# A change to a kernel

A Trainium2 kernel in Tile for eight cores. Each change is traced through the code before it is run; then its result is given, and at the end why.

## The inputs

From the reference program:

~~~python
kernel_name = 'mk_prb_d1_jaxref_r8_f12407'
~~~

The reference program's inputs, by name, type and shape, before any split over the cores:

~~~text
L0_attn_x: bfloat16 [16, 256, 128]
L0_attn_a_log: bfloat16 [128, 16]
L0_attn_b: bfloat16 [128, 16]
L0_attn_c: bfloat16 [128, 16]
L0_attn_dt_w: bfloat16 [128, 128]
L0_attn_dt_b: bfloat16 [128]
L0_attn_conv_w: bfloat16 [128, 1, 3]
L0_attn_conv_b: bfloat16 [128]
L0_ffn_ln_g: bfloat16 [128]
L0_ffn_ln_b: bfloat16 [128]
L0_ffn_Wq: bfloat16 [128, 1024]
L0_ffn_Wk: bfloat16 [128, 1024]
L0_ffn_Wv: bfloat16 [128, 1024]
L0_ffn_q_scale: bfloat16 [16, 1, 64]
L0_ffn_k_scale: bfloat16 [16, 1, 64]
L0_ffn_Wo: bfloat16 [1024, 128]
L0_ffn_gate_w: bfloat16 [128, 8]
L0_ffn_gate_b: bfloat16 [8]
L0_ffn_w1: bfloat16 [8, 128, 512]
L0_ffn_b1: bfloat16 [8, 512]
L0_ffn_w2: bfloat16 [8, 512, 128]
L0_ffn_b2: bfloat16 [8, 128]
~~~

## The kernel

This version passes the check below. Parts that the changes do not touch are left out, as marked.

~~~python
import concourse.bass as bass
import concourse.tile as tile
from concourse import mybir
F32 = mybir.dt.float32
BF16 = mybir.dt.bfloat16
ACT = mybir.ActivationFunctionType
ALU = mybir.AluOpType
AX = mybir.AxisListType
NB = 4
HP = 8
NE = 8
FK = 4
DS = 16
LIMIT = 60.0
NSA = 5
def input_shard_spec():
    return {"L0_attn_x": (("core_a", "core_b", "hbm"), None, None)}
def kernel(tc, ins, outs):
    nc = tc.nc
    out = outs[0]
    x = ins["L0_attn_x"]
    P = 128
    with (
        tc.sbuf_pool(name="const", bufs=1) as cp,
        tc.sbuf_pool(name="work", bufs=2) as wp,
        tc.psum_pool(name="psS", bufs=2) as psS,
        tc.psum_pool(name="psM", bufs=3) as psM,
        tc.psum_pool(name="psY", bufs=1) as psY,
    ):
        def ct(name, shape, dt=BF16):
            return cp.tile(shape, dt, name=name)
        def pm(name, shape, dt=F32):
            return psM.tile(shape, dt, name=name, tag="mm")
        def after(later, *earlier):
            for e in earlier:
                tc.add_manual_dep(later.ins, e.ins.name, mybir.DependencyInfo(
                    mybir.DependencyClass.NoSync, mybir.DependencyReason.DATA), reason="order on one engine")
        nc.scalar.preload_act_table_set("natural_log_exp_and_others")
        x_sb = ct("x_sb", [P, NB, P])
        nc.sync.dma_start(out=x_sb[:], in_=x.rearrange("b (h p) d -> p (b h) d", p=P))
# ... lines 41 to 56 left out
        for i, n in enumerate(["L0_attn_a_log", "L0_attn_b", "L0_attn_c"]):
            nc.sync.dma_start(out=abc[:, i, :], in_=ins[n][:, :])
        qk8 = ct("qk8", [HP, 2, P])
        nc.sync.dma_start(out=qk8[:, 0, :], in_=ins["L0_ffn_q_scale"].rearrange("(k h) o d -> k (h o d)", h=2))
        nc.sync.dma_start(out=qk8[:, 1, :], in_=ins["L0_ffn_k_scale"].rearrange("(k h) o d -> k (h o d)", h=2))
        ident = ct("ident", [P, P])
        nc.gpsimd.memset(ident[:], 0.0)
        nc.gpsimd.affine_select(out=ident[:], in_=ident[:], compare_op=ALU.not_equal, fill=1.0, base=0,
                                pattern=[[-1, P]], channel_multiplier=1)
        wz = ct("wz", [P, 512])
        nc.vector.memset(wz[:], 0.0)
        wps = pm("wps", [P, 512])
        for i in range(13):
            nc.tensor.matmul(out=wps[:], lhsT=wz[:, 0:P], rhs=wz[:], start=True, stop=True)
        eps = ct("eps", [P, 3], F32)
        nc.vector.memset(eps[:, 0:1], 1e-5)
        nc.vector.memset(eps[:, 1:2], 1e-10)
        nc.vector.memset(eps[:, 2:3], 1e-12)
        xnT = ct("xnT", [P, 2, 258])
        nc.gpsimd.memset(xnT[:, :, 0:258:257], 0.0)
        blk = ct("blk", [P, 64])
        nc.gpsimd.memset(blk[:], 0.0)
        for half in range(2):
            nc.gpsimd.memset(blk[64 * half:64 * half + 64, 32 + half:33 + half], 1.0)
        def stats(src, mv, js, tag):
            for j in js:
                st = wp.tile([P, 6], F32, name="st" + tag, bufs=4)
                nc.vector.bn_stats(out=st[:], in_=src[:, j, :])
                nc.vector.bn_aggr(out=mv[:, j, :], in_=st[:])
        def rsqrt(dst, src, scale, bias):
            nc.scalar.activation(out=dst, in_=src, func=ACT.Ln, scale=scale, bias=bias)
            nc.scalar.activation(out=dst, in_=dst, func=ACT.Exp, scale=-0.5)
        mv = ct("mv", [P, NB, 2], F32)
        stats(x_sb, mv, range(NB), "a")
        r2 = ct("r2", [P, NB], F32)
        rsqrt(r2[:], mv[:, :, 1], 1.0 + 1e-5, eps[:, 1:2])
        r1 = ct("r1", [P, NB], F32)
        rsqrt(r1[:], mv[:, :, 1], 1.0, eps[:, 0:1])
        gbf = ct("gbf", [P, 4], F32)
        nc.scalar.copy(out=gbf[:, 0:2], in_=cols[:, 0:2])
        hn = ct("hn", [P, NB, P])
        xn = ct("xn", [P, NB, P])
        hT = ct("hT", [P, NB * P])
        tp = pm("tp", [P, NB, P], BF16)
        for j in range(NB):
            nc.vector.tensor_scalar(out=hn[:, j, :], in0=x_sb[:, j, :], scalar1=mv[:, j, 0:1], scalar2=r2[:, j:j + 1],
                                    op0=ALU.subtract, op1=ALU.mult)
            tr = nc.tensor.transpose(tp[:, j, :], hn[:, j, :], ident[:])
        for j in range(4):
            after(nc.tensor.matmul(out=wps[:], lhsT=wz[:, 0:P], rhs=wz[:], start=True, stop=True), tr)
        rbc = ct("rbc", [P, HP, 2, 512])
        GR = ((0, 1, 2, 3), (4, 5, 6, 7))
        raw = ct("raw", [P, HP, 2, 512])
        va = ct("va", [P, NB, 16, 65])
        pqs, sqs, sss, pvs = {}, {}, {}, {}
        last_rbc = [None]
        def project(hp):
            pq = pqs[hp] = psS.tile([P, 2, 512], F32, name="S", tag="S")
            for qk, w in enumerate((wq, wk)):
                nc.tensor.matmul(out=pq[:, qk, :], lhsT=w[:, hp * P:(hp + 1) * P], rhs=hT[:], start=True, stop=True)
        def keep(hp):
            if hp == 5:
                nc.vector.tensor_copy(out=raw[:, hp], in_=pqs[hp][:])
            else:
                nc.scalar.copy(out=raw[:, hp], in_=pqs[hp][:])
        def square(hp):
            sq = sqs[hp] = wp.tile([P, 2, 512], BF16, name="sq", bufs=4)
            if hp == 4:
                for qk in range(2):
                    nc.gpsimd.tensor_tensor(out=sq[:, qk, :], in0=raw[:, hp, qk, :], in1=raw[:, hp, qk, :], op=ALU.mult)
            else:
                nc.vector.tensor_tensor(out=sq[:], in0=raw[:, hp], in1=raw[:, hp], op=ALU.mult)
        def sums(g, hps):
            if g not in sss:
                sss[g] = pm("ss", [P, 512])
            for hp in hps:
                for qk in range(2):
                    c = 32 * (2 * (hp % 2) + qk)
                    m = 32 - 2 * (hp // 2)
                    nc.tensor.matmul(out=sss[g][c:c + 32, :], lhsT=blk[:, m:m + 32], rhs=sqs[hp][:, qk, :],
                                     start=(hp < GR[g][0] + 2), stop=(hp >= GR[g][-1] - 1), tile_position=(0, c))
        def norms(g):
            rl = wp.tile([P, 512], F32, name="rl")
            rn = wp.tile([P, 512], BF16, name="rn")
            nc.scalar.activation(out=rl[:], in_=sss[g][:], func=ACT.Ln, bias=eps[:, 2:3])
            nc.scalar.activation(out=rn[:], in_=rl[:], func=ACT.Exp, scale=-0.5)
            for hp in GR[g]:
                for qk in range(2):
                    r0 = 32 * (2 * (hp % 2) + qk) + 2 * (hp // 2)
                    last_rbc[0] = nc.sync.dma_start(out=rbc[:, hp, qk, :], in_=rn[r0:r0 + 2, :].unsqueeze(1).broadcast_to([2, 64, 512]))
        def values(k):
            pv = pvs[k] = psS.tile([P, 2, 512], F32, name="S", tag="S")
            for half in range(2):
                nc.tensor.matmul(out=pv[:, half, :], lhsT=hT[:, k * P:(k + 1) * P],
                                 rhs=wv[:, half * 512:(half + 1) * 512], start=True, stop=True)
        def keep_values(k):
            src = pvs[k][:].rearrange("p a (h d) -> p (a h) d", d=64)
            if k % 2:
                nc.scalar.copy(out=va[:, k, :, 0:64], in_=src)
            else:
                nc.vector.tensor_copy(out=va[:, k, :, 0:64], in_=src)
        qT = raw[:, :, 0, :]
        kT = raw[:, :, 1, :]
        def normed(hp):
            nc.vector.scalar_tensor_tensor(out=qT[:, hp, :], in0=qT[:, hp, :], scalar=ccol[:, hp:hp + 1],
                                           in1=rbc[:, hp, 0, :], op0=ALU.mult, op1=ALU.mult)
            nc.vector.tensor_tensor(out=kT[:, hp, :], in0=kT[:, hp, :], in1=rbc[:, hp, 1, :], op=ALU.mult)
        c8 = ct("c8", [HP, P])
# ... lines 165 to 169 left out
        dt_ = ct("dt_", [P, 512], F32)
        u = ct("u", [P, 512], F32)
        sp = ct("sp", [P, DS], F32)
        spm = ct("spm", [P, DS], F32)
        wbc = ct("wbc", [P, DS], F32)
        dg = ct("dg", [P, DS, P])
        def dgs(a, b):
            for d in range(a, b):
                nc.gpsimd.tensor_scalar(out=dg[:, d, :], in0=ident[:], scalar1=wbc[:, d:d + 1], scalar2=None, op0=ALU.mult)
        ET = mybir.EngineType
        with tc.manual_schedule(engines={ET.PE, ET.Activation, ET.DVE, ET.Pool}):
# ... lines 181 to 261 left out
            keep_values(3)
        def late(*a, **k):
            after(nc.sync.dma_start(*a, **k), last_rbc[0])
        x_pj = ct("x_pj", [P, NB, P])
        late(out=x_pj[:], in_=x.rearrange("b (q j) d -> (b q) j d", j=NB))
        lnb_bc = ct("lnb_bc", [P, P])
        late(out=lnb_bc[:], in_=ins["L0_ffn_ln_b"][:].unsqueeze(0).broadcast_to([P, P]))
        wo = ct("wo", [P, HP, P])
# ... lines 270 to 274 left out
        b1t = ct("b1t", [NE, 512])
# ... lines 276 to 278 left out
        w1 = ct("w1", [P, NE, 512])
        w2 = ct("w2", [P, NE, FK, P])
        for e in range(0, NE, 4):
            late(out=w1[:, e:e + 4, :], in_=ins["L0_ffn_w1"][e:e + 4].rearrange("e d f -> d e f"))
            late(out=w2[:, e:e + 4], in_=ins["L0_ffn_w2"][e:e + 4].rearrange("e (p k) d -> p e k d", k=FK))
        lng_bc = ct("lng_bc", [P, P])
        late(out=lng_bc[:], in_=ins["L0_ffn_ln_g"][:].unsqueeze(0).broadcast_to([P, P]))
        o_sb = ct("o_sb", [P, NB, 1024])
        oT = ct("oT", [P, HP, 512])
        wop = None
        last_wo = [None]
        def wo_acc(hp):
            for j in range(NB):
                last_wo[0] = nc.tensor.matmul(out=wop[j // 2][:, j % 2, :], lhsT=oT[:, hp, j:512:NB], rhs=wo[:, hp, :],
                                 start=(hp == 0 and j % 2 == 0), stop=(hp == HP - 1), skip_group_check=True)
        pTs = {}
        def probs(hp, b):
            S = psS.tile([P, 2, 512], F32, name="S", tag="S")
            t0 = b * 256
            for h in range(2):
                s = slice(64 * h, 64 * h + 64)
                nc.tensor.matmul(out=S[:, h, 0:256], lhsT=kT[s, hp, t0:t0 + 128], rhs=qT[s, hp, t0:t0 + 256],
                                 start=True, stop=True)
                nc.tensor.matmul(out=S[:, h, 256:384], lhsT=kT[s, hp, t0 + 128:t0 + 256],
                                 rhs=qT[s, hp, t0 + 128:t0 + 256], start=True, stop=True)
            pT = pTs[hp, b] = wp.tile([P, 2, 384], BF16, name="pT", bufs=6)
            nc.scalar.activation(out=pT[:], in_=S[:, :, 0:384], func=ACT.Exp)
            v = pT[:].rearrange("p h (n c) -> p h n c", c=128)[:, :, 0:3:2, :]
            nc.gpsimd.affine_select(out=v, in_=v, compare_op=ALU.is_ge, fill=0.0, base=0,
                                    pattern=[[0, 2], [0, 2], [1, 128]], channel_multiplier=-1)
        def heads_out(hp, b):
            pT = pTs.pop((hp, b))
            av = pm("av", [P, 2, 2, 65])
            for h in range(2):
                hh = 2 * hp + h
                nc.tensor.matmul(out=av[:, 0, h, :], lhsT=pT[:, h, 0:128], rhs=va[:, 2 * b, hh, :], start=True, stop=True)
                nc.tensor.matmul(out=av[:, 1, h, :], lhsT=pT[:, h, 128:256], rhs=va[:, 2 * b, hh, :], start=True, stop=False)
                nc.tensor.matmul(out=av[:, 1, h, :], lhsT=pT[:, h, 256:384], rhs=va[:, 2 * b + 1, hh, :], start=False, stop=True)
            rc = wp.tile([P, 2, 2, 1], F32, name="rc", bufs=3)
            nc.vector.reciprocal(out=rc[:], in_=av[:, :, :, 64:65])
            ov = o_sb[:, 2 * b:2 * b + 2, hp * P:(hp + 1) * P].rearrange("p n (h d) -> p n h d", h=2)
            nc.vector.tensor_tensor(out=ov, in0=av[:, :, :, 0:64], in1=rc[:].broadcast_to([P, 2, 2, 64]), op=ALU.mult)
        def flip(hp):
            to = pm("to", [P, 4, P], BF16)
            for k in range(NB):
                nc.tensor.transpose(to[:, k, :], o_sb[:, k, hp * P:(hp + 1) * P], ident[:])
            if hp % 2:
                nc.scalar.copy(out=oT[:, hp, :], in_=to[:].rearrange("p k c -> p (k c)"))
            else:
                nc.vector.tensor_copy(out=oT[:, hp, :], in_=to[:].rearrange("p k c -> p (k c)"))
        for t in range(HP + 3):
            if t >= 3:
                hp = t - 3
                flip(hp)
                if hp == HP - 2:
                    wop = [psS.tile([P, 4, 256], F32, name="S", tag="S")[:, 0].rearrange("p (j c) -> p j c", j=2) for i in range(2)]
                    for i in range(hp):
                        wo_acc(i)
                if wop is not None:
                    wo_acc(hp)
            if 0 <= t - 2 < HP:
                heads_out(t - 2, 0)
                heads_out(t - 2, 1)
            if 0 <= t - 1 < HP:
                probs(t - 1, 0)
                probs(t - 1, 1)
            if 0 < t < HP:
                normed(t)
        yacc = psY.tile([P, NB, P], F32, name="yacc", tag="y")
        nc.tensor.matmul(out=yacc[:].rearrange("p k c -> p (k c)"), lhsT=ident[:],
                         rhs=x_pj[:].rearrange("p k c -> p (k c)"), start=True, stop=False, skip_group_check=True)
        nc.tensor.matmul(out=yacc[:], lhsT=ident[:], rhs=lnb_bc[:].unsqueeze(1).broadcast_to([P, NB, P]),
                         start=False, stop=False, skip_group_check=True)
        dA = ct("dA", [P, DS, 512], F32)
        dAs = [nc.scalar.activation(out=dA[:, d, :], in_=dt_[:], func=ACT.Exp, scale=sp[:, d:d + 1]) for d in range(DS)]
        s_ds = {}
        def scan(d):
            s_ds[d] = wp.tile([P, 512], BF16, name="s_d", bufs=8)
            return nc.vector.tensor_tensor_scan(out=s_ds[d][:], data0=dA[:, d, :], data1=u[:], initial=0.0,
                                                op0=ALU.mult, op1=ALU.add)
        def collect(d):
            for j in range(NB):
                nc.tensor.matmul(out=yacc[:, j, :], lhsT=s_ds[d][:, j:512:NB], rhs=dg[:, d, :], start=False,
                                 stop=(d == DS - 1), skip_group_check=True)
        for d in range(NSA):
            scan(d)
            collect(d)
        b1ps = pm("b1ps", [P, FK, NE], BF16)
        for f in range(FK):
            nc.tensor.transpose(b1ps[:, f, :], b1t[:, f:512:FK], ident[0:NE, 0:NE])
        b1c = ct("b1c", [P, FK, NE], F32)
        nc.vector.tensor_copy(out=b1c[:], in_=b1ps[:])
        cm = ct("cm", [HP, 1])
        nc.vector.tensor_reduce(out=cm[:], in_=c8[:], axis=AX.X, op=ALU.max, apply_absolute_value=True)
        cmp_ = pm("cmp_", [1, HP], BF16)
        nc.tensor.transpose(cmp_[:], cm[:], ident[0:HP, 0:HP])
        cmx = ct("cmx", [1, 1], F32)
        nc.vector.tensor_reduce(out=cmx[:], in_=cmp_[:], axis=AX.X, op=ALU.max)
        flag = ct("flag", [1, 1], mybir.dt.int32)
        nc.vector.tensor_scalar(out=flag[:], in0=cmx[:], scalar1=LIMIT, scalar2=None, op0=ALU.is_gt)
        wps = pm("wps", [P, 512])
        def warm(n, *behind):
            for _ in range(n):
                after(nc.tensor.matmul(out=wps[:], lhsT=wz[:, 0:P], rhs=wz[:], start=True, stop=True), *behind)
        warm(9, last_wo[0])
        mv2 = ct("mv2", [P, NB, 2], F32)
        for i in range(2):
            for j in range(2):
                st = wp.tile([P, 6], F32, name="stb", bufs=4)
                nc.vector.bn_stats(out=st[:], in_=wop[i][:, j, :])
                nc.vector.bn_aggr(out=mv2[:, 2 * i + j, :], in_=st[:])
        r3 = ct("r3", [P, NB], F32)
        nc.scalar.activation(out=r3[:], in_=mv2[:, :, 1], func=ACT.Ln, bias=eps[:, 0:1])
        nc.scalar.activation(out=r3[:], in_=r3[:], func=ACT.Exp, scale=-0.5)
        mr = ct("mr", [P, NB, 1], F32)
        nc.vector.scalar_tensor_tensor(out=mr[:], in0=mv2[:, :, 0:1], scalar=-1.0, in1=r3[:].unsqueeze(2), op0=ALU.mult, op1=ALU.mult)
        h2n = [ct(f"h2n{j}", [P, P]) for j in range(NB)]
        tp3 = pm("tp3", [P, NB, P], BF16)
        for j in (0, 2, 1, 3):
            if j < 2:
                nc.vector.tensor_scalar(out=h2n[j][:], in0=wop[0][:, j, :], scalar1=mv2[:, j, 0:1], scalar2=r3[:, j:j + 1],
                                        op0=ALU.subtract, op1=ALU.mult)
            else:
                last_ln = nc.scalar.activation(out=h2n[j][:], in_=wop[1][:, j - 2, :], func=ACT.Identity, scale=r3[:, j:j + 1], bias=mr[:, j, :])
            tr = nc.tensor.transpose(tp3[:, j, :], h2n[j][:], ident[:])
        table = nc.scalar.preload_act_table_set("gelu_apprx_tanh_and_others")
        after(table, last_ln, *dAs)
        warm(3, tr)
        h2T = ct("h2T", [P, 512])
        nc.vector.tensor_scalar(out=h2T[:], in0=tp3[:].rearrange("p k c -> p (k c)"), scalar1=gbf[:, 0:1], scalar2=gbf[:, 1:2],
                                op0=ALU.mult, op1=ALU.add)
        with tc.manual_schedule(engines={mybir.EngineType.PE}):
            banks = [psS.tile([P, 2, 512], F32, name="S", tag="S") for _ in range(2)]
            bank = [banks[i // 2][:, i % 2, :] for i in range(4)]
            hid, po, mos, gelus = {}, {}, {}, []
            def up(i):
                nc.tensor.matmul(out=bank[i % 4], lhsT=w1[:, i // FK, i % FK:512:FK], rhs=h2T[:], start=True, stop=True)
            def gelu(i):
                e, f = divmod(i, FK)
                if f == 0:
                    hid[e] = wp.tile([P, FK, 512], BF16, name="hid")
                gelus.append(nc.scalar.activation(out=hid[e][:, f, :], in_=bank[i % 4], func=ACT.Gelu_apprx_tanh, bias=b1c[:, f, e:e + 1]))
                after(gelus[-1], table)
            def down(i):
                e, f = divmod(i, FK)
                if f == 0:
                    po[e] = pm("po", [P, NB, P])
                for j in range(NB):
                    nc.tensor.matmul(out=po[e][:, j, :], lhsT=hid[e][:, f, j * P:(j + 1) * P], rhs=w2[:, e, f, :],
                                     start=(f == 0 and j == 0), stop=(f == FK - 1), skip_group_check=True)
            up(0)
            up(1)
            gp = pm("gp", [P, NB, NE])
            for j in range(NB):
                nc.tensor.matmul(out=gp[:, j, :], lhsT=h2T[:, j * P:(j + 1) * P], rhs=gw[:], start=True, stop=True)
            up(2)
            gm = ct("gm", [P, NB, 1], F32)
            gs = ct("gs", [P, NB, NE], F32)
            nc.vector.tensor_tensor(out=gs[:], in0=gp[:], in1=gb[:].unsqueeze(1).broadcast_to([P, NB, NE]), op=ALU.add)
            nc.vector.tensor_reduce(out=gm[:], in_=gs[:], axis=AX.X, op=ALU.max)
            nc.vector.tensor_tensor(out=gs[:], in0=gs[:], in1=gm[:].broadcast_to([P, NB, NE]), op=ALU.subtract)
            gexp = nc.scalar.activation(out=gs[:], in_=gs[:], func=ACT.Tanh, scale=0.5)
            after(gexp, table)
            gden = ct("gden", [P, NB, NE], F32)
            nc.vector.tensor_scalar(out=gden[:], in0=gs[:], scalar1=-1.0, scalar2=1.0, op0=ALU.mult, op1=ALU.add)
            nc.vector.reciprocal(out=gden[:], in_=gden[:])
            nc.vector.scalar_tensor_tensor(out=gs[:], in0=gs[:], scalar=1.0, in1=gden[:], op0=ALU.add, op1=ALU.mult)
            nc.vector.tensor_reduce(out=gm[:], in_=gs[:], axis=AX.X, op=ALU.add)
            nc.vector.reciprocal(out=gm[:], in_=gm[:])
            nc.vector.tensor_tensor(out=gs[:], in0=gs[:], in1=gm[:].broadcast_to([P, NB, NE]), op=ALU.mult)
            gsb = ct("gsb", [P, NB, NE])
            gate_done = nc.vector.tensor_copy(out=gsb[:], in_=gs[:])
            acc = [ct(f"acc{i}", [P, NB, P], F32) for i in range(2)]
            fin = ct("fin", [P, NB, P], F32)
            late_scans = list(range(NSA, DS))
            when = {min(NE * FK - 1, int(6 + 2.5 * n)): d for n, d in enumerate(late_scans)}
            for i in range(NE * FK + 1):
                if i < NE * FK:
                    gelu(i)
                if i + 3 < NE * FK:
                    up(i + 3)
                if i >= 1:
                    down(i - 1)
                    e, f = divmod(i - 1, FK)
                    if f == FK - 1:
                        if e == NE - 1:
                            for j in range(NB):
                                nc.vector.scalar_tensor_tensor(out=fin[:, j, :], in0=po[e][:, j, :], scalar=gs[:, j, e:e + 1],
                                                               in1=acc[(e - 1) % 2][:, j, :], op0=ALU.mult, op1=ALU.add)
                        elif e == 0:
                            mo = wp.tile([P, NB, P], F32, name="mo")
                            nc.vector.tensor_tensor(out=mo[:], in0=po[e][:], in1=gs[:, :, e:e + 1].broadcast_to([P, NB, P]), op=ALU.mult)
                            mo0 = mo
                        else:
                            mo = wp.tile([P, NB, P], F32, name="mo")
                            nc.vector.tensor_tensor(out=mo[:], in0=po[e][:], in1=gs[:, :, e:e + 1].broadcast_to([P, NB, P]), op=ALU.mult)
                            nc.gpsimd.tensor_tensor(out=acc[e % 2][:], in0=acc[(e - 1) % 2][:], in1=mo[:], op=ALU.add)
                if i == 6:
                    gtp = pm("gtp", [NE, NB, P], BF16)
                    for j in range(NB):
                        nc.tensor.transpose(gtp[:, j, :], gsb[:, j, :], ident[:])
                    gsT = ct("gsT", [NE, NB, P])
                    nc.vector.tensor_copy(out=gsT[:], in_=gtp[:])
                if i == 7:
                    b2s = pm("b2s", [P, NB, P])
                    for j in range(NB):
                        nc.tensor.matmul(out=b2s[:, j, :], lhsT=gsT[:, j, :], rhs=b2t[:], start=True, stop=True)
                    nc.vector.tensor_tensor(out=acc[0][:], in0=b2s[:], in1=mo0[:], op=ALU.add)
                if i in (1, 4, 6, 9, 11, 14, 16, 18, 21, 23, 25) and late_scans:
                    after(scan(late_scans.pop(0)), gate_done)
                if i in when:
                    collect(when[i])
        table = nc.scalar.preload_act_table_set("abs_reciprocal_sqrt_and_small")
        after(table, *gelus)
        mv3 = ct("mv3", [P, NB, 2], F32)
        r4 = ct("r4", [P, NB], F32)
        res = [ct(f"res{i}", [P, 2 * P]) for i in range(2)]
        every = [ct(f"every{i}", [P, 8, 2 * P]) for i in range(2)]
        def last_sum(table):
            for i in range(2):
                js = (2 * i, 2 * i + 1)
# ... lines 500 to 510 left out
        ov = out.rearrange("(r b) (q j) d -> (b q) r j d", r=8, j=NB)
        def gather():
            with tc.collective(replica_groups=[list(range(8))], shared_outs=[e[:] for e in every], sems=2) as cc:
                for i in range(2):
                    cc.remote_dma_broadcast_einops(every[i][:], res[i][:], remote_sem=cc.sems[i], repeat="R p f -> S p R f")
                for i in range(2):
                    cc.wait_inc(cc.sems[i], 16, acquire=[every[i][:]])
            for i in range(2):
                for h in range(2):
                    nc.sync.dma_start(out=ov[:, 4 * h:4 * h + 4, 2 * i:2 * i + 2, :],
                                      in_=every[i][:].rearrange("p r (j d) -> p r j d", j=2)[:, 4 * h:4 * h + 4])
        gather()
        def again():
            for hp in range(HP):
                for b in range(2):
                    t0 = b * 256
                    S = psS.tile([P, 2, 512], F32, name="S", tag="S")
# ... lines 528 to 543 left out
                    rm = wp.tile([P, 4, 1], F32, name="rm")
# ... lines 545 to 555 left out
                    nc.vector.tensor_copy(out=ps, in_=pt[:])
                    av = pm("av", [P, 2, 2, 64])
                    for h in range(2):
                        hh = 2 * hp + h
                        nc.tensor.matmul(out=av[:, 0, h, :], lhsT=ps[:, h, 0, :], rhs=va[:, 2 * b, hh, 0:64], start=True, stop=True)
                        nc.tensor.matmul(out=av[:, 1, h, :], lhsT=ps[:, h, 1, :], rhs=va[:, 2 * b, hh, 0:64], start=True, stop=False)
                        nc.tensor.matmul(out=av[:, 1, h, :], lhsT=ps[:, h, 2, :], rhs=va[:, 2 * b + 1, hh, 0:64], start=False, stop=True)
                    nc.vector.tensor_copy(out=o_sb[:, 2 * b:2 * b + 2, hp * P:(hp + 1) * P],
                                          in_=av[:].rearrange("p n h d -> p n (h d)"))
                flip(hp)
            wo2 = pm("wo2", [P, NB, P])
            for hp in range(HP):
                for j in range(NB):
                    nc.tensor.matmul(out=wo2[:, j, :], lhsT=oT[:, hp, j:512:NB], rhs=wo[:, hp, :],
                                     start=(hp == 0 and j == 0), stop=(hp == HP - 1), skip_group_check=True)
            stats(wo2, mv2, range(NB), "d")
            rsqrt(r3[:], mv2[:, :, 1], 1.0, eps[:, 0:1])
            tp4 = pm("tp4", [P, NB, P], BF16)
            for j in range(NB):
                nc.vector.tensor_scalar(out=h2n[j][:], in0=wo2[:, j, :], scalar1=mv2[:, j, 0:1], scalar2=r3[:, j:j + 1],
                                        op0=ALU.subtract, op1=ALU.mult)
                nc.tensor.transpose(tp4[:, j, :], h2n[j][:], ident[:])
            nc.vector.tensor_scalar(out=h2T[:], in0=tp4[:].rearrange("p k c -> p (k c)"), scalar1=gbf[:, 0:1], scalar2=gbf[:, 1:2],
# ... lines 579 to 598 left out
            for e in range(NE):
                hd = wp.tile([P, FK, 512], BF16, name="hid")
                for f in range(FK):
                    up2 = psS.tile([P, 2, 512], F32, name="S", tag="S")
# ... lines 603 to 618 left out
~~~

## The check

Each version is built for the chip and then run in the instruction-level simulator with its race detector on. The run must end, and the outputs must be finite and agree with the reference within bounds. A version can fail by a data race, a semaphore race, a deadlock, NaN or inf, wrong values, a read of memory that it has not written, or a refusal by the build. The simulator fills memory that was never written with NaN and refuses most reads of bytes that still belong to an earlier tile. Tile gives a tile its slot at its first write; tiles of one tag take their slots in the order in which the code first writes them, while other ready work may be reordered; a deadlock over slots is found when the kernel is built.

## Change 1, to the kernel above

~~~diff
--- before.py
+++ after.py
@@ -12,7 +12,6 @@
 FK = 4
 DS = 16
 LIMIT = 60.0
-NSA = 5
 def input_shard_spec():
     return {"L0_attn_x": (("core_a", "core_b", "hbm"), None, None)}
 def kernel(tc, ins, outs):
@@ -24,13 +23,16 @@
         tc.sbuf_pool(name="const", bufs=1) as cp,
         tc.sbuf_pool(name="work", bufs=2) as wp,
         tc.psum_pool(name="psS", bufs=2) as psS,
-        tc.psum_pool(name="psM", bufs=3) as psM,
+        tc.psum_pool(name="psM", bufs=2) as psM,
+        tc.psum_pool(name="psX", bufs=1) as psX,
         tc.psum_pool(name="psY", bufs=1) as psY,
     ):
         def ct(name, shape, dt=BF16):
             return cp.tile(shape, dt, name=name)
         def pm(name, shape, dt=F32):
             return psM.tile(shape, dt, name=name, tag="mm")
+        def px(name, shape, dt=F32):
+            return psX.tile(shape, dt, name=name, tag="x")
         def after(later, *earlier):
             for e in earlier:
                 tc.add_manual_dep(later.ins, e.ins.name, mybir.DependencyInfo(
@@ -65,8 +67,8 @@
                                 pattern=[[-1, P]], channel_multiplier=1)
         wz = ct("wz", [P, 512])
         nc.vector.memset(wz[:], 0.0)
-        wps = pm("wps", [P, 512])
-        for i in range(13):
+        wps = px("wps", [P, 512])
+        for i in range(11):
             nc.tensor.matmul(out=wps[:], lhsT=wz[:, 0:P], rhs=wz[:], start=True, stop=True)
         eps = ct("eps", [P, 3], F32)
         nc.vector.memset(eps[:, 0:1], 1e-5)
@@ -84,14 +86,14 @@
                 nc.vector.bn_stats(out=st[:], in_=src[:, j, :])
                 nc.vector.bn_aggr(out=mv[:, j, :], in_=st[:])
         def rsqrt(dst, src, scale, bias):
-            nc.scalar.activation(out=dst, in_=src, func=ACT.Ln, scale=scale, bias=bias)
-            nc.scalar.activation(out=dst, in_=dst, func=ACT.Exp, scale=-0.5)
+            return (nc.scalar.activation(out=dst, in_=src, func=ACT.Ln, scale=scale, bias=bias),
+                    nc.scalar.activation(out=dst, in_=dst, func=ACT.Exp, scale=-0.5))
         mv = ct("mv", [P, NB, 2], F32)
         stats(x_sb, mv, range(NB), "a")
         r2 = ct("r2", [P, NB], F32)
-        rsqrt(r2[:], mv[:, :, 1], 1.0 + 1e-5, eps[:, 1:2])
+        r2_done = rsqrt(r2[:], mv[:, :, 1], 1.0 + 1e-5, eps[:, 1:2])[1]
         r1 = ct("r1", [P, NB], F32)
-        rsqrt(r1[:], mv[:, :, 1], 1.0, eps[:, 0:1])
+        after(rsqrt(r1[:], mv[:, :, 1], 1.0, eps[:, 0:1])[0], r2_done)
         gbf = ct("gbf", [P, 4], F32)
         nc.scalar.copy(out=gbf[:, 0:2], in_=cols[:, 0:2])
         hn = ct("hn", [P, NB, P])
@@ -128,7 +130,7 @@
                 nc.vector.tensor_tensor(out=sq[:], in0=raw[:, hp], in1=raw[:, hp], op=ALU.mult)
         def sums(g, hps):
             if g not in sss:
-                sss[g] = pm("ss", [P, 512])
+                sss[g] = px("ss", [P, 512])
             for hp in hps:
                 for qk in range(2):
                     c = 32 * (2 * (hp % 2) + qk)
@@ -285,73 +287,54 @@
         late(out=lng_bc[:], in_=ins["L0_ffn_ln_g"][:].unsqueeze(0).broadcast_to([P, P]))
         o_sb = ct("o_sb", [P, NB, 1024])
         oT = ct("oT", [P, HP, 512])
-        wop = None
-        last_wo = [None]
-        def wo_acc(hp):
-            for j in range(NB):
-                last_wo[0] = nc.tensor.matmul(out=wop[j // 2][:, j % 2, :], lhsT=oT[:, hp, j:512:NB], rhs=wo[:, hp, :],
-                                 start=(hp == 0 and j % 2 == 0), stop=(hp == HP - 1), skip_group_check=True)
-        pTs = {}
-        def probs(hp, b):
-            S = psS.tile([P, 2, 512], F32, name="S", tag="S")
+        dA = ct("dA", [P, DS, 512], F32)
+        def logits(u):
+            hp, b = divmod(u, 2)
+            S = Ss[u] = psS.tile([P, 2, 512], F32, name="S", tag="S")
             t0 = b * 256
-            for h in range(2):
-                s = slice(64 * h, 64 * h + 64)
-                nc.tensor.matmul(out=S[:, h, 0:256], lhsT=kT[s, hp, t0:t0 + 128], rhs=qT[s, hp, t0:t0 + 256],
-                                 start=True, stop=True)
-                nc.tensor.matmul(out=S[:, h, 256:384], lhsT=kT[s, hp, t0 + 128:t0 + 256],
-                                 rhs=qT[s, hp, t0 + 128:t0 + 256], start=True, stop=True)
-            pT = pTs[hp, b] = wp.tile([P, 2, 384], BF16, name="pT", bufs=6)
-            nc.scalar.activation(out=pT[:], in_=S[:, :, 0:384], func=ACT.Exp)
-            v = pT[:].rearrange("p h (n c) -> p h n c", c=128)[:, :, 0:3:2, :]
+            for c, k, w in ((0, 0, 256), (256, 128, 128)):
+                for h in range(2):
+                    s = slice(64 * h, 64 * h + 64)
+                    nc.tensor.matmul(out=S[:, h, c:c + w], lhsT=kT[s, hp, t0 + k:t0 + k + 128],
+                                     rhs=qT[s, hp, t0 + k:t0 + k + w], start=True, stop=True)
+        def probs(u):
+            pT = pTs[u] = wp.tile([P, 2, 384], BF16, name="pT", bufs=6)
+            nc.scalar.activation(out=pT[:], in_=Ss.pop(u)[:, :, 0:384], func=ACT.Exp)
+        def causal(u):
+            v = pTs[u][:].rearrange("p h (n c) -> p h n c", c=128)[:, :, 0:3:2, :]
             nc.gpsimd.affine_select(out=v, in_=v, compare_op=ALU.is_ge, fill=0.0, base=0,
                                     pattern=[[0, 2], [0, 2], [1, 128]], channel_multiplier=-1)
-        def heads_out(hp, b):
-            pT = pTs.pop((hp, b))
-            av = pm("av", [P, 2, 2, 65])
+        def heads_out(u):
+            hp, b = divmod(u, 2)
+            pT = pTs.pop(u)
+            av = avs[u] = pm("av", [P, 2, 2, 65])
             for h in range(2):
                 hh = 2 * hp + h
                 nc.tensor.matmul(out=av[:, 0, h, :], lhsT=pT[:, h, 0:128], rhs=va[:, 2 * b, hh, :], start=True, stop=True)
                 nc.tensor.matmul(out=av[:, 1, h, :], lhsT=pT[:, h, 128:256], rhs=va[:, 2 * b, hh, :], start=True, stop=False)
                 nc.tensor.matmul(out=av[:, 1, h, :], lhsT=pT[:, h, 256:384], rhs=va[:, 2 * b + 1, hh, :], start=False, stop=True)
+        def heads_norm(u):
+            hp, b = divmod(u, 2)
+            av = avs.pop(u)
             rc = wp.tile([P, 2, 2, 1], F32, name="rc", bufs=3)
             nc.vector.reciprocal(out=rc[:], in_=av[:, :, :, 64:65])
             ov = o_sb[:, 2 * b:2 * b + 2, hp * P:(hp + 1) * P].rearrange("p n (h d) -> p n h d", h=2)
             nc.vector.tensor_tensor(out=ov, in0=av[:, :, :, 0:64], in1=rc[:].broadcast_to([P, 2, 2, 64]), op=ALU.mult)
         def flip(hp):
-            to = pm("to", [P, 4, P], BF16)
+            to = tos[hp] = pm("to", [P, 4, P], BF16)
             for k in range(NB):
                 nc.tensor.transpose(to[:, k, :], o_sb[:, k, hp * P:(hp + 1) * P], ident[:])
-            if hp % 2:
-                nc.scalar.copy(out=oT[:, hp, :], in_=to[:].rearrange("p k c -> p (k c)"))
-            else:
-                nc.vector.tensor_copy(out=oT[:, hp, :], in_=to[:].rearrange("p k c -> p (k c)"))
-        for t in range(HP + 3):
-            if t >= 3:
-                hp = t - 3
-                flip(hp)
-                if hp == HP - 2:
-                    wop = [psS.tile([P, 4, 256], F32, name="S", tag="S")[:, 0].rearrange("p (j c) -> p j c", j=2) for i in range(2)]
-                    for i in range(hp):
-                        wo_acc(i)
-                if wop is not None:
-                    wo_acc(hp)
-            if 0 <= t - 2 < HP:
-                heads_out(t - 2, 0)
-                heads_out(t - 2, 1)
-            if 0 <= t - 1 < HP:
-                probs(t - 1, 0)
-                probs(t - 1, 1)
-            if 0 < t < HP:
-                normed(t)
+        def keep_flip(hp):
+            nc.vector.tensor_copy(out=oT[:, hp, :], in_=tos.pop(hp)[:].rearrange("p k c -> p (k c)"))
+        Ss, pTs, avs, tos, s_ds = {}, {}, {}, {}, {}
+        wop = px("wop", [P, NB, P])
         yacc = psY.tile([P, NB, P], F32, name="yacc", tag="y")
-        nc.tensor.matmul(out=yacc[:].rearrange("p k c -> p (k c)"), lhsT=ident[:],
-                         rhs=x_pj[:].rearrange("p k c -> p (k c)"), start=True, stop=False, skip_group_check=True)
-        nc.tensor.matmul(out=yacc[:], lhsT=ident[:], rhs=lnb_bc[:].unsqueeze(1).broadcast_to([P, NB, P]),
-                         start=False, stop=False, skip_group_check=True)
-        dA = ct("dA", [P, DS, 512], F32)
-        dAs = [nc.scalar.activation(out=dA[:, d, :], in_=dt_[:], func=ACT.Exp, scale=sp[:, d:d + 1]) for d in range(DS)]
-        s_ds = {}
+        def wo_acc(hp):
+            for j in range(NB):
+                nc.tensor.matmul(out=wop[:, j, :], lhsT=oT[:, hp, j:512:NB], rhs=wo[:, hp, :],
+                                 start=(hp == 0 and j == 0), stop=(hp == HP - 1), skip_group_check=True)
+        def decay(d):
+            nc.scalar.activation(out=dA[:, d, :], in_=dt_[:], func=ACT.Exp, scale=sp[:, d:d + 1])
         def scan(d):
             s_ds[d] = wp.tile([P, 512], BF16, name="s_d", bufs=8)
             return nc.vector.tensor_tensor_scan(out=s_ds[d][:], data0=dA[:, d, :], data1=u[:], initial=0.0,
@@ -360,53 +343,79 @@
             for j in range(NB):
                 nc.tensor.matmul(out=yacc[:, j, :], lhsT=s_ds[d][:, j:512:NB], rhs=dg[:, d, :], start=False,
                                  stop=(d == DS - 1), skip_group_check=True)
-        for d in range(NSA):
-            scan(d)
-            collect(d)
-        b1ps = pm("b1ps", [P, FK, NE], BF16)
-        for f in range(FK):
-            nc.tensor.transpose(b1ps[:, f, :], b1t[:, f:512:FK], ident[0:NE, 0:NE])
+        def warm(n):
+            wps = psS.tile([P, 2, 512], F32, name="S", tag="S")
+            for _ in range(n):
+                nc.tensor.matmul(out=wps[:, 0, :], lhsT=wz[:, 0:P], rhs=wz[:], start=True, stop=True)
         b1c = ct("b1c", [P, FK, NE], F32)
-        nc.vector.tensor_copy(out=b1c[:], in_=b1ps[:])
-        cm = ct("cm", [HP, 1])
-        nc.vector.tensor_reduce(out=cm[:], in_=c8[:], axis=AX.X, op=ALU.max, apply_absolute_value=True)
-        cmp_ = pm("cmp_", [1, HP], BF16)
-        nc.tensor.transpose(cmp_[:], cm[:], ident[0:HP, 0:HP])
-        cmx = ct("cmx", [1, 1], F32)
-        nc.vector.tensor_reduce(out=cmx[:], in_=cmp_[:], axis=AX.X, op=ALU.max)
-        flag = ct("flag", [1, 1], mybir.dt.int32)
-        nc.vector.tensor_scalar(out=flag[:], in0=cmx[:], scalar1=LIMIT, scalar2=None, op0=ALU.is_gt)
-        wps = pm("wps", [P, 512])
-        def warm(n, *behind):
-            for _ in range(n):
-                after(nc.tensor.matmul(out=wps[:], lhsT=wz[:, 0:P], rhs=wz[:], start=True, stop=True), *behind)
-        warm(9, last_wo[0])
         mv2 = ct("mv2", [P, NB, 2], F32)
-        for i in range(2):
-            for j in range(2):
+        r3 = ct("r3", [P, NB], F32)
+        mr = ct("mr", [P, NB, 1], F32)
+        h2n = [ct(f"h2n{j}", [P, P]) for j in range(NB)]
+        h2T = ct("h2T", [P, 512])
+        NU = 2 * HP
+        NORMED = {0: 4, 2: 5, 5: 6, 8: 7}
+        SCANS = {3: 0, 7: 1, 11: 2, 15: 3, 17: 4}
+        DECAYS = {1: (2,), 3: (3,), 5: (4,), 7: (5,), 9: (6,), 11: (7,), 13: (8,), 15: (9, 10, 11, 12, 13, 14, 15)}
+        with tc.manual_schedule(engines={ET.PE, ET.Activation, ET.DVE, ET.Pool}):
+            decay(0)
+            logits(0)
+            decay(1)
+            for hp in (1, 2, 3):
+                normed(hp)
+            for s in range(NU + 4):
+                if s + 1 < NU:
+                    logits(s + 1)
+                if s < NU:
+                    probs(s)
+                    causal(s)
+                for d in DECAYS.get(s, ()):
+                    decay(d)
+                if 0 <= s - 2 < NU:
+                    heads_out(s - 2)
+                    heads_norm(s - 2)
+                if s % 2 == 0 and s >= 4:
+                    flip((s - 4) // 2)
+                    keep_flip((s - 4) // 2)
+                if s % 2 and s >= 5:
+                    wo_acc((s - 5) // 2)
+                if s in NORMED:
+                    normed(NORMED[s])
+                if s == 6:
+                    nc.tensor.matmul(out=yacc[:].rearrange("p k c -> p (k c)"), lhsT=ident[:],
+                                     rhs=x_pj[:].rearrange("p k c -> p (k c)"), start=True, stop=False, skip_group_check=True)
+                    nc.tensor.matmul(out=yacc[:], lhsT=ident[:], rhs=lnb_bc[:].unsqueeze(1).broadcast_to([P, NB, P]),
+                                     start=False, stop=False, skip_group_check=True)
+                if s - 2 in SCANS and s >= 9:
+                    collect(SCANS[s - 2])
+                if s == 8:
+                    collect(SCANS[3])
+                if s in SCANS:
+                    scan(SCANS[s])
+                if s == NU + 2:
+                    b1ps = pm("b1ps", [P, FK, NE], BF16)
+                    for f in range(FK):
+                        nc.tensor.transpose(b1ps[:, f, :], b1t[:, f:512:FK], ident[0:NE, 0:NE])
+                    nc.vector.tensor_copy(out=b1c[:], in_=b1ps[:])
+            warm(9)
+            for j in range(NB):
                 st = wp.tile([P, 6], F32, name="stb", bufs=4)
-                nc.vector.bn_stats(out=st[:], in_=wop[i][:, j, :])
-                nc.vector.bn_aggr(out=mv2[:, 2 * i + j, :], in_=st[:])
-        r3 = ct("r3", [P, NB], F32)
-        nc.scalar.activation(out=r3[:], in_=mv2[:, :, 1], func=ACT.Ln, bias=eps[:, 0:1])
-        nc.scalar.activation(out=r3[:], in_=r3[:], func=ACT.Exp, scale=-0.5)
-        mr = ct("mr", [P, NB, 1], F32)
-        nc.vector.scalar_tensor_tensor(out=mr[:], in0=mv2[:, :, 0:1], scalar=-1.0, in1=r3[:].unsqueeze(2), op0=ALU.mult, op1=ALU.mult)
-        h2n = [ct(f"h2n{j}", [P, P]) for j in range(NB)]
-        tp3 = pm("tp3", [P, NB, P], BF16)
-        for j in (0, 2, 1, 3):
-            if j < 2:
-                nc.vector.tensor_scalar(out=h2n[j][:], in0=wop[0][:, j, :], scalar1=mv2[:, j, 0:1], scalar2=r3[:, j:j + 1],
-                                        op0=ALU.subtract, op1=ALU.mult)
-            else:
-                last_ln = nc.scalar.activation(out=h2n[j][:], in_=wop[1][:, j - 2, :], func=ACT.Identity, scale=r3[:, j:j + 1], bias=mr[:, j, :])
-            tr = nc.tensor.transpose(tp3[:, j, :], h2n[j][:], ident[:])
-        table = nc.scalar.preload_act_table_set("gelu_apprx_tanh_and_others")
-        after(table, last_ln, *dAs)
-        warm(3, tr)
-        h2T = ct("h2T", [P, 512])
-        nc.vector.tensor_scalar(out=h2T[:], in0=tp3[:].rearrange("p k c -> p (k c)"), scalar1=gbf[:, 0:1], scalar2=gbf[:, 1:2],
-                                op0=ALU.mult, op1=ALU.add)
+                nc.vector.bn_stats(out=st[:], in_=wop[:, j, :])
+                nc.vector.bn_aggr(out=mv2[:, j, :], in_=st[:])
+            rsqrt(r3[:], mv2[:, :, 1], 1.0, eps[:, 0:1])
+            nc.vector.scalar_tensor_tensor(out=mr[:], in0=mv2[:, :, 0:1], scalar=-1.0, in1=r3[:].unsqueeze(2), op0=ALU.mult, op1=ALU.mult)
+            tp3 = pm("tp3", [P, NB, P], BF16)
+            for j in (0, 2, 1, 3):
+                if j < 2:
+                    nc.vector.tensor_scalar(out=h2n[j][:], in0=wop[:, j, :], scalar1=mv2[:, j, 0:1], scalar2=r3[:, j:j + 1],
+                                            op0=ALU.subtract, op1=ALU.mult)
+                else:
+                    nc.scalar.activation(out=h2n[j][:], in_=wop[:, j, :], func=ACT.Identity, scale=r3[:, j:j + 1], bias=mr[:, j, :])
+                nc.tensor.transpose(tp3[:, j, :], h2n[j][:], ident[:])
+            table = nc.scalar.preload_act_table_set("gelu_apprx_tanh_and_others")
+            warm(3)
+            nc.vector.tensor_scalar(out=h2T[:], in0=tp3[:].rearrange("p k c -> p (k c)"), scalar1=gbf[:, 0:1], scalar2=gbf[:, 1:2],
+                                    op0=ALU.mult, op1=ALU.add)
         with tc.manual_schedule(engines={mybir.EngineType.PE}):
             banks = [psS.tile([P, 2, 512], F32, name="S", tag="S") for _ in range(2)]
             bank = [banks[i // 2][:, i % 2, :] for i in range(4)]
@@ -428,7 +437,7 @@
                                      start=(f == 0 and j == 0), stop=(f == FK - 1), skip_group_check=True)
             up(0)
             up(1)
-            gp = pm("gp", [P, NB, NE])
+            gp = px("gp", [P, NB, NE])
             for j in range(NB):
                 nc.tensor.matmul(out=gp[:, j, :], lhsT=h2T[:, j * P:(j + 1) * P], rhs=gw[:], start=True, stop=True)
             up(2)
@@ -448,9 +457,13 @@
             nc.vector.tensor_tensor(out=gs[:], in0=gs[:], in1=gm[:].broadcast_to([P, NB, NE]), op=ALU.mult)
             gsb = ct("gsb", [P, NB, NE])
             gate_done = nc.vector.tensor_copy(out=gsb[:], in_=gs[:])
+            cm = ct("cm", [HP, 1])
+            nc.vector.tensor_reduce(out=cm[:], in_=c8[:], axis=AX.X, op=ALU.max, apply_absolute_value=True)
+            cmx = ct("cmx", [1, 1], F32)
+            flag = ct("flag", [1, 1], mybir.dt.int32)
             acc = [ct(f"acc{i}", [P, NB, P], F32) for i in range(2)]
             fin = ct("fin", [P, NB, P], F32)
-            late_scans = list(range(NSA, DS))
+            late_scans = list(range(len(SCANS), DS))
             when = {min(NE * FK - 1, int(6 + 2.5 * n)): d for n, d in enumerate(late_scans)}
             for i in range(NE * FK + 1):
                 if i < NE * FK:
@@ -465,25 +478,34 @@
                             for j in range(NB):
                                 nc.vector.scalar_tensor_tensor(out=fin[:, j, :], in0=po[e][:, j, :], scalar=gs[:, j, e:e + 1],
                                                                in1=acc[(e - 1) % 2][:, j, :], op0=ALU.mult, op1=ALU.add)
+                        elif e == NE - 2:
+                            for j in range(NB):
+                                nc.vector.scalar_tensor_tensor(out=acc[e % 2][:, j, :], in0=po[e][:, j, :], scalar=gs[:, j, e:e + 1],
+                                                               in1=acc[(e - 1) % 2][:, j, :], op0=ALU.mult, op1=ALU.add)
                         elif e == 0:
-                            mo = wp.tile([P, NB, P], F32, name="mo")
+                            mo = wp.tile([P, NB, P], F32, name="mo", bufs=3)
                             nc.vector.tensor_tensor(out=mo[:], in0=po[e][:], in1=gs[:, :, e:e + 1].broadcast_to([P, NB, P]), op=ALU.mult)
                             mo0 = mo
                         else:
-                            mo = wp.tile([P, NB, P], F32, name="mo")
+                            mo = wp.tile([P, NB, P], F32, name="mo", bufs=3)
                             nc.vector.tensor_tensor(out=mo[:], in0=po[e][:], in1=gs[:, :, e:e + 1].broadcast_to([P, NB, P]), op=ALU.mult)
-                            nc.gpsimd.tensor_tensor(out=acc[e % 2][:], in0=acc[(e - 1) % 2][:], in1=mo[:], op=ALU.add)
-                if i == 6:
-                    gtp = pm("gtp", [NE, NB, P], BF16)
+                            nc.gpsimd.tensor_tensor(out=acc[e % 2][:], in0=mo0[:] if e == 1 else acc[(e - 1) % 2][:], in1=mo[:], op=ALU.add)
+                if i == 8:
+                    gtp = px("gtp", [NE, NB, P], BF16)
                     for j in range(NB):
                         nc.tensor.transpose(gtp[:, j, :], gsb[:, j, :], ident[:])
                     gsT = ct("gsT", [NE, NB, P])
                     nc.vector.tensor_copy(out=gsT[:], in_=gtp[:])
-                if i == 7:
-                    b2s = pm("b2s", [P, NB, P])
+                if i == 10:
+                    b2s = px("b2s", [P, NB, P])
                     for j in range(NB):
                         nc.tensor.matmul(out=b2s[:, j, :], lhsT=gsT[:, j, :], rhs=b2t[:], start=True, stop=True)
-                    nc.vector.tensor_tensor(out=acc[0][:], in0=b2s[:], in1=mo0[:], op=ALU.add)
+                    nc.vector.tensor_tensor(out=acc[1][:], in0=b2s[:], in1=acc[1][:], op=ALU.add)
+                if i == 16:
+                    cmp_ = px("cmp_", [1, HP], BF16)
+                    nc.tensor.transpose(cmp_[:], cm[:], ident[0:HP, 0:HP])
+                    nc.vector.tensor_reduce(out=cmx[:], in_=cmp_[:], axis=AX.X, op=ALU.max)
+                    nc.vector.tensor_scalar(out=flag[:], in0=cmx[:], scalar1=LIMIT, scalar2=None, op0=ALU.is_gt)
                 if i in (1, 4, 6, 9, 11, 14, 16, 18, 21, 23, 25) and late_scans:
                     after(scan(late_scans.pop(0)), gate_done)
                 if i in when:
@@ -563,6 +585,7 @@
                     nc.vector.tensor_copy(out=o_sb[:, 2 * b:2 * b + 2, hp * P:(hp + 1) * P],
                                           in_=av[:].rearrange("p n h d -> p n (h d)"))
                 flip(hp)
+                keep_flip(hp)
             wo2 = pm("wo2", [P, NB, P])
             for hp in range(HP):
                 for j in range(NB):
~~~

### Trace

1. Hunks in order.
 - `NSA` is removed. Pools become psS 2, psM 2, psX 1, psY 1; `px` is added with tag "x".
 - `wps` moves to `px`, with 11 warm-up matmuls instead of 13.
 - `rsqrt` returns its two instructions, and r1's Ln is ordered after r2's Exp.
 - `ss` moves to `px`.
 - The attention section becomes one `manual_schedule` over PE, Activation, DVE and Pool. It has `logits`, `probs`, `causal`, `heads_out`, `heads_norm`, `flip`, `keep_flip`, a one-bank `wop`, `decay`, and tables for scans, decays and normed heads.
 - `gp`, `gtp`, `b2s` and `cmp_` move to `px`; the flag is computed at i == 16.
 - The acc chain is rewired, with `mo` at 3 buffers and expert 6 done by `scalar_tensor_tensor`.
 - `again` gains `keep_flip(hp)`.

2. PSUM space. A psS tile is [P, 2, 512] F32, 4 KiB or 2 banks, so two tiles take 4 banks. psM takes 2, psX 1, psY 1, for 8 in all. The Trainium skill's PSUM page gives 8 banks of 2 KiB per partition, so the space is exactly filled. `wop` [P, 4, 128] F32 is 2048 bytes, one bank. SBUF grows by one `mo`, 2 KiB per partition; the total cannot be formed from the printed lines.

3. Does the unit loop keep every index in order? NU = 16, so s runs 0 to 19.
 - First trips: before the loop `logits(0)` writes slot A. s=0: `logits(1)` takes slot B, `probs(0)` reads A. s=1: `logits(2)` waits for `probs(0)`, already issued. s=2: `logits(3)`, `probs(2)`, `heads_out(0)`.
 - Middle, s=8: `logits(9)`, `probs(8)`, `heads_out(6)`, `flip(2)`, `normed(7)`, `collect(0)`.
 - Last: `heads_out(15)` at s=17, `flip(7)` at 18, `wo_acc(7)` at 19.
 `flip(hp)` at 2hp+4 follows `heads_norm(2hp+1)` at 2hp+3. `wo_acc(hp)` at 2hp+5 follows `keep_flip(hp)` at 2hp+4. Each reader is written after its writer.

4. Is every `normed(hp)` before `logits(2hp)`? `NORMED = {0: 4, 2: 5, 5: 6, 8: 7}`; hp 4 is first used by `logits(8)` at s=7, hp 5 at s=9, hp 6 at s=11, hp 7 at s=13. All come later. Heads 1 to 3 are normed before the loop. `normed(0)` stands in neither version's printed calls, so it belongs to the omitted lines 181 to 261; the old loop's `0 < t < HP` also skipped it.

5. Can the fixed order on four engines deadlock over psM's two slots? Sequence: av0 A, av1 B, av2 at s=4 reuses A after `heads_norm(0)`, `to` of `flip(0)` reuses B after `heads_norm(1)`. At s=5 av3 reuses A after `heads_norm(2)`, written just before. At the end: av15, to7, b1ps, tp3, each needing only reads already written. `pT` has 6 slots; `probs(s)` needs unit s-6 gone, and `heads_out(s-6)` was written at s-4. Every wait points backwards in the written order, so no cycle forms here.

6. psS at the end: logits 14 and 15, then `warm(9)`, `warm(3)`, then `banks`. The warm tiles are only written, by PE, and wait on `probs(14)` and `probs(15)`, which come earlier. Nothing reads them.

7. psX in one slot: wps, ss, ss, wop, gp, gtp, b2s, cmp_. `wop` is first written at s=5, and its last readers are the h2n operations, all before `gp`. `gp` is freed by the `gs` addition, `gtp` at i=8 by the `gsT` copy, `b2s` at i=10 by the acc[1] addition, and `cmp_` comes at 16. PE at i=8 waits for `gsb`, which needs only `gp` and Tanh. That closes. Between the two `ss` tiles, the second's first matmul must wait for `norms(0)`; the calls are in omitted lines 181 to 261, so this stays unread.

8. Does the shared `wop` bank break accumulation? `start=(hp == 0 and j == 0)` clears the whole bank once. The j = 1, 2, 3 matmuls at hp=0 find clear bits and overwrite; later hp add. No other tile is in that bank. The same holds for yacc: start at s=6, first `collect` at s=8.

9. Now one bank is read by two engines: `nc.vector.tensor_scalar(... in0=wop[:, j, :]` for j = 0, 1 and `nc.scalar.activation(... in_=wop[:, j, :]` for j = 2, 3. Before, these were two banks. The skill's PSUM page says that even read with read by two engines collides in one bank and quadrant. Tile, however, serializes any two engines' accesses to the same bank within one tensor, reads included, and the section fixes the order of instructions without removing the generated waits. The cost is time; the order DVE 0, ACT 2, DVE 1, ACT 3 has no cycle.

10. `logits` now alternates h inside c. h=0 uses partitions 0 to 63 and bank 0 of S, h=1 partitions 64 to 127 and bank 1. The TensorE page allows different row tiles to run together, and the PSUM page forbids them sharing a bank at once. Each bank here sees one row tile, so no clash. A second `start=True` in a bank clears bits but keeps the first columns' data, and neither piece accumulates.

11. Scans and decays. `SCANS` d = 0 to 4 at s = 3, 7, 11, 15, 17; their decays come before the loop (0, 1) and at s = 1, 3, 5. Decays reach 8 at s=13 and 9 to 15 at s=15, so all 16 rows of dA are written. Collects: d=0 at s=8, since s=5 is barred by `s >= 9`; then 9, 13, 17, 19. Each d is collected once, after its scan, and d=0 after yacc's start. `len(SCANS)` is 5, the former NSA. Does the parameter `u` of `logits` disturb `scan`? It is local; `scan` still reads the outer tile `u`.

12. The acc chain. e=0 at i=4: mo0. e=1 at i=8: acc[1] = mo0 + mo1. i=10: acc[1] += b2s. e=2 at i=12: acc[0] = acc[1] + mo2. e=5: acc[1]. e=6: `acc[e % 2]` = acc[0] from acc[1]. e=7: fin from acc[0]. The sum contains all eight terms and b2 once. GpSimd reads only SBUF; the DVE forms have one PSUM input.

13. Tables. The Gelu preload now follows the Exp, Ln and Identity instructions by fixed Activation order, and gelus and Tanh keep `after(..., table)`. `flag` is written at i=16, before the hidden use after it. `again` now calls `keep_flip`, so oT is written; the omitted parts of `again` and `last_sum`, and any use there of `NSA`, `wps` or "mo", are not visible.

14. Weighing: no printed line yields a fault. The riskiest new access is the single-bank `wop` read by DVE and ScalarE, closed by Tile's same-bank serialization within a tensor. The residual risk is the omitted section against one psX slot and two psM slots, which would show as a deadlock. The forecast is a pass.

Verdict before the run: it passes the check (chance of passing: 77 in 100).

### Result

The version passed the check.

## Why change 1 passed

A near version read memory that it had not written, or went out of bounds:

~~~text
concourse.bass_interp.WorkerFailure: Worker process crashed during simulation: 1 (exit code 1), 2 (exit code 1), 3 (exit code 1), 4 (exit code 1), 5 (exit code 1), 6 (exit code 1), 7 (exit code 1), 8 (exit code 1)
Worker 1 raised RuntimeError: Attempt to read data for sbuf tensor acc0_937 (id: 128) accessed memory that's uninitialized
(The other workers' errors are in this exception's `raised`, and on stderr.)
~~~

From that version to this one:

~~~diff
--- before.py
+++ after.py
@@ -355,4 +355,5 @@
         h2T = ct("h2T", [P, 512])
         NU = 2 * HP
+        NORMED = {0: 4, 2: 5, 5: 6, 8: 7}
         SCANS = {3: 0, 7: 1, 11: 2, 15: 3, 17: 4}
         DECAYS = {1: (2,), 3: (3,), 5: (4,), 7: (5,), 9: (6,), 11: (7,), 13: (8,), 15: (9, 10, 11, 12, 13, 14, 15)}
@@ -361,4 +362,6 @@
             logits(0)
             decay(1)
+            for hp in (1, 2, 3):
+                normed(hp)
             for s in range(NU + 4):
                 if s + 1 < NU:
@@ -377,6 +380,6 @@
                 if s % 2 and s >= 5:
                     wo_acc((s - 5) // 2)
-                if s % 2 == 0 and s // 2 + 1 < HP:
-                    normed(s // 2 + 1)
+                if s in NORMED:
+                    normed(NORMED[s])
                 if s == 6:
                     nc.tensor.matmul(out=yacc[:].rearrange("p k c -> p (k c)"), lhsT=ident[:],
@@ -487,5 +490,5 @@
                             mo = wp.tile([P, NB, P], F32, name="mo", bufs=3)
                             nc.vector.tensor_tensor(out=mo[:], in0=po[e][:], in1=gs[:, :, e:e + 1].broadcast_to([P, NB, P]), op=ALU.mult)
-                            nc.gpsimd.tensor_tensor(out=acc[e % 2][:], in0=acc[(e - 1) % 2][:], in1=mo[:], op=ALU.add)
+                            nc.gpsimd.tensor_tensor(out=acc[e % 2][:], in0=mo0[:] if e == 1 else acc[(e - 1) % 2][:], in1=mo[:], op=ALU.add)
                 if i == 8:
                     gtp = px("gtp", [NE, NB, P], BF16)
@@ -494,9 +497,9 @@
                     gsT = ct("gsT", [NE, NB, P])
                     nc.vector.tensor_copy(out=gsT[:], in_=gtp[:])
-                if i == 12:
+                if i == 10:
                     b2s = px("b2s", [P, NB, P])
                     for j in range(NB):
                         nc.tensor.matmul(out=b2s[:, j, :], lhsT=gsT[:, j, :], rhs=b2t[:], start=True, stop=True)
-                    nc.vector.tensor_tensor(out=acc[0][:], in0=b2s[:], in1=mo0[:], op=ALU.add)
+                    nc.vector.tensor_tensor(out=acc[1][:], in0=b2s[:], in1=acc[1][:], op=ALU.add)
                 if i == 16:
                     cmp_ = px("cmp_", [1, HP], BF16)
~~~

The accumulator chain could most easily have broken. This change moves the bias block from i == 7 to i == 10, so `acc[0]` is no longer filled before expert 1 finishes at i = 8. Expert 1's addition was `acc[e % 2] = acc[(e - 1) % 2] + mo`, which reads `acc[0]`.

`in0=mo0[:] if e == 1 else acc[(e - 1) % 2][:]` keeps it right. `mo0` is written at i = 4, so `acc[1]` = mo0 + mo1 at i = 8. The b2 term is added to `acc[1]` at i = 10, and expert 2 writes `acc[0]` at i = 12 from the full sum. Every accumulator is written before its first read.

The near version lacks that line. Its bias block runs at i == 12, while the expert 1 addition at i = 8 reads `acc[0]`, which nothing has written. The message names `acc0_937` as uninitialized, which fits that read. Its block would also have replaced expert 2's sum in `acc[0]` with `b2s` + `mo0` (not run that far). The rule, from the message and the check, is that most SBUF reads need an earlier write of the same tile. In the original kernel, i == 7 came before i = 8.

The trace in hindsight. Step 12 decided it: mo0 at i=4, `acc[1]` = mo0 + mo1 at i=8, b2 at i=10, expert 2 at i=12, all eight terms and b2 once. Recounted, these hold, and they close the fault of the near version. Step 14 ranked the single-bank `wop` read as riskiest instead, while the near version's fault was in the accumulators.

Steps 4, 7 and 13 leaned on omitted lines (`normed(0)`, the `ss` calls, `again`, `last_sum`). The pass settles that no deadlock over slots and no build refusal arises there. It does not settle what a chip would do with the `wop` reads.

To carry over. When a block that seeds a ping-pong accumulator is moved to a later loop trip, list the trip of each buffer's first write and first read. Check that the first addition takes a source already written, and that the moved term enters the sum exactly once.
